# A change to a kernel

A Trainium2 kernel in raw Bass. Each change is traced through the code before it is run; then its result is given, and at the end why.

## The inputs

From the reference program:

~~~python
kernel_name = 'mk_adaln_ffn_d2_seqx_r8_b0f2a8'
~~~

The reference program's inputs, by name, type and shape:

~~~text
x: float32 [128, 32, 512]
itok_B_0_15: int32 [128]
itok_B_0_30: int32 [128]
L0_cond_weights: float32 [16, 32, 32]
L0_ffn_W_base: float32 [512, 512]
L0_ffn_b_base: float32 [512]
L0_ffn_enc0: float32 [32, 512]
L0_ffn_enc1: float32 [8, 512]
L0_ffn_coefs0: float32 [3, 512, 32]
L0_ffn_coefs1: float32 [3, 512, 8]
L0_ffn_mask0: bool [3, 512, 32]
L0_ffn_mask1: bool [3, 512, 8]
L1_cond_weights: float32 [32, 32, 32]
L1_ffn_kernel: bool [512, 512]
L1_ffn_scale: float32 []
~~~

## The kernel

This version passes the check below.

~~~python
from contextlib import ExitStack
import numpy as np
import concourse.bass as bass
from concourse import mybir
from concourse.bass import IndirectOffsetOnAxis
P = 128
SAMPLES, C, T = 128, 32, 512
PER_TILE = P // C
TILES = SAMPLES // PER_TILE
CHUNKS = T // P
KINDS0, KINDS1 = 16, 32
EXPERTS, R0, R1 = 3, 32, 8
R = R0 + R1
HALF = T // 2 + 1
SCALING = 16.0 / 32.0
LAYERS = 2
RING = 3
FIRST_MIX = 2
MIDDLE = TILES - 2
def fourier_basis():
    t = np.arange(HALF, dtype=np.float64)
    f = np.empty((T, HALF), np.float64)
    f[0] = 1.0 / np.sqrt(T)
    for k in range(1, (T - 1) // 2 + 1):
        angle = 2.0 * np.pi * ((k * t) % T) / T
        f[2 * k - 1] = np.sqrt(2.0 / T) * np.cos(angle)
        f[2 * k] = np.sqrt(2.0 / T) * np.sin(angle)
        f[2 * k, t * 2 % T == 0] = 0.0
    f[T - 1] = np.where(t % 2 == 0, 1.0, -1.0) / np.sqrt(T)
    return np.ascontiguousarray(f.reshape(P, CHUNKS // 2, 2, HALF).transpose(2, 0, 1, 3).astype(np.float32))
def build(nc, x, kinds_in, mix0, w_base, b_base, enc, coefs, masks,
          mix1, sign_bits, scale, basis, out):
    f32, f32r, u8 = mybir.dt.float32, mybir.dt.float32r, mybir.dt.uint8
    i32, u32 = mybir.dt.int32, mybir.dt.uint32
    ALU, ACT = mybir.AluOpType, mybir.ActivationFunctionType
    bf16 = mybir.dt.bfloat16
    x_tiles = x.rearrange("(n s) c t -> n (s c) t", s=PER_TILE)
    out_tiles = out.rearrange("(n s) c t -> n (s c) t", s=PER_TILE)
    mix_rows = [mix.rearrange("k c d -> (k c) d") for mix in (mix0, mix1)]
    ctx = ExitStack()
    with ctx:
        def sb(name, shape, dt):
            return ctx.enter_context(nc.sbuf_tensor(name, shape, dt))
        def bank(name):
            return ctx.enter_context(nc.psum_tensor(name, [P, T], f32))
        def sem(name):
            return ctx.enter_context(nc.semaphore(name))
        kinds = sb("kinds", [P, TILES, LAYERS], i32)
        channel = sb("channel", [P, 1], i32)
        partition = sb("partition", [P, 1], i32)
        row_of = sb("row_of", [P, TILES, LAYERS], i32)
        row_now = sb("row_now", [P, RING, LAYERS], i32)
        gathered = sb("gathered", [P, RING, LAYERS, C], f32)
        blocks = sb("blocks", [P, RING, LAYERS, P], f32)
        idle = sb("idle", [P, T], bf16)
        w_sb = sb("w_sb", [P, CHUNKS, T], f32)
        basis_sb = sb("basis_sb", [P, 2, CHUNKS // 2, HALF], f32)
        coefs_sb = sb("coefs_sb", [P, EXPERTS, CHUNKS * R], f32)
        masks_sb = sb("masks_sb", [P, EXPERTS, CHUNKS * R], u8)
        masked = sb("masked", [P, EXPERTS, CHUNKS * R], f32)
        pair = sb("pair", [P, CHUNKS * R], f32)
        decode = sb("decode", [P, CHUNKS, P], f32)
        enc_sb = sb("enc_sb", [P, T], f32)
        odd_part = sb("odd_part", [P, HALF], f32)
        mirrored = sb("mirrored", [P, HALF], f32)
        constant2 = sb("constant2", [P, 1], f32)
        spectrum = sb("spectrum", [P, T], f32)
        bits_sb = sb("bits_sb", [P, CHUNKS, T], u8)
        a_high = sb("a_high", [P, CHUNKS, T], f32r)
        a_low = sb("a_low", [P, CHUNKS, T], f32r)
        b_sign = sb("b_sign", [P, CHUNKS, T], f32r)
        ident = sb("ident", [P, P], f32)
        bias = sb("bias", [P, T], f32)
        scale_sb = sb("scale_sb", [P, 1], f32)
        warm = sb("warm", [P, 1], f32)
        x_in = sb("x_in", [P, RING, T], f32)
        x1 = sb("x1", [P, RING, T], f32)
        y0_high = sb("y0_high", [P, T], f32r)
        y0_low = sb("y0_low", [P, T], f32r)
        y1_high = sb("y1_high", [P, T], f32r)
        y1_low = sb("y1_low", [P, T], f32r)
        y0_ps, y1_ps, f0_ps, f1_ps = bank("y0_ps"), bank("y1_ps"), bank("f0_ps"), bank("f1_ps")
        a_ps = [bank(f"a_ps{k}") for k in range(CHUNKS)]
        halves = [slice(half * T // 2, (half + 1) * T // 2) for half in range(2)]
        end_ps = [a_ps[half][:, 0:T // 2] for half in range(2)]
        mirror_sides = [slice(0, HALF), slice(HALF, T)]
        odd_ps, even_ps = y1_ps[:, 0:HALF], f1_ps[:, 0:HALF]
        kinds_loaded, partition_ready, channel_ready, row_of_ready = (
            sem("kinds_loaded"), sem("partition_ready"), sem("channel_ready"), sem("row_of_ready"))
        blocks_zero, idle_zero = sem("blocks_zero"), sem("idle_zero")
        w_loaded = [sem(f"w_loaded{half}") for half in range(2)]
        basis_loaded = [sem(f"basis_loaded{parity}") for parity in range(2)]
        coefs_loaded, masks_loaded = sem("coefs_loaded"), sem("masks_loaded")
        enc_loaded, bits_loaded, bias_loaded, scale_loaded = (
            sem("enc_loaded"), sem("bits_loaded"), sem("bias_loaded"), sem("scale_loaded"))
        ident_zero, ident_ready = sem("ident_zero"), sem("ident_ready")
        masked_ready, pair_ready, decode_ready = sem("masked_ready"), sem("pair_ready"), sem("decode_ready")
        enc_zero, decode_zero = sem("enc_zero"), sem("decode_zero")
        odd_done, even_done, odd_ready = sem("odd_done"), sem("even_done"), sem("odd_ready")
        constant_ready, mirrored_ready, spectrum_ready = sem("constant_ready"), sem("mirrored_ready"), sem("spectrum_ready")
        a_done, a_high_ready, a_low_ready, b_ready = sem("a_done"), sem("a_high_ready"), sem("a_low_ready"), sem("b_ready")
        x_loaded = [sem(f"x_loaded{s}") for s in range(RING)]
        stored = [sem(f"stored{s}") for s in range(RING)]
        rows_gathered = [sem(f"rows_gathered{s}") for s in range(RING)]
        rows_named = sem("rows_named")
        expanded = sem("expanded")
        ended = sem("ended")
        biased = sem("biased")
        mixed0, y0_high_ready, y0_low_ready, fed0, x1_ready = (
            sem("mixed0"), sem("y0_high_ready"), sem("y0_low_ready"), sem("fed0"), sem("x1_ready"))
        mixed1, y1_high_ready, y1_low_ready, fed1, out_ready = (
            sem("mixed1"), sem("y1_high_ready"), sem("y1_low_ready"), sem("fed1"), sem("out_ready"))
        block = ctx.enter_context(nc.Block())
        def load_w(queue, half):
            part = slice(2 * half, 2 * half + 2)
            queue.dma_start(w_sb[:, part, :], w_base.rearrange("(c p) d -> p c d", p=P)[:, part, :]).then_inc(w_loaded[half], 16)
        @block.sync
        def _(sp):
            sp.dma_start(coefs_sb[:, :, :], coefs).then_inc(coefs_loaded, 16)
            sp.dma_start(basis_sb[:, 1], basis[1]).then_inc(basis_loaded[1], 16)
            load_w(sp, 0)
            sp.wait_ge(enc_zero, 1)
            sp.dma_start(enc_sb[0:R, :], enc).then_inc(enc_loaded, 16)
            sp.dma_start(bias[:, :], b_base.partition_broadcast(P)).then_inc(bias_loaded, 16)
            sp.dma_start(x_in[:, 1, :], x_tiles[1]).then_inc(x_loaded[1], 16)
            sp.dma_start(bits_sb[:, :, :], sign_bits.rearrange("(c p) f -> p c f", p=P)).then_inc(bits_loaded, 16)
            sp.dma_start(scale_sb[:, :], scale.partition_broadcast(P)).then_inc(scale_loaded, 16)
            sp.dma_start(x_in[:, 2, :], x_tiles[2]).then_inc(x_loaded[2], 16)
            def load(tile, slot):
                sp.wait_ge(mixed0, tile - RING + 1)
                sp.wait_ge(biased, tile - RING + 1)
                sp.dma_start(x_in[:, slot, :], x_tiles[bass.ds(tile, 1)].rearrange("a p t -> (a p) t")
                             ).then_inc(x_loaded[slot], 16)
            def store(tile, slot):
                sp.wait_ge(out_ready, tile + 1)
                sp.dma_start(out_tiles[bass.ds(tile, 1)].rearrange("a p t -> (a p) t"), x1[:, slot, :]
                             ).then_inc(stored[slot], 16)
            looped = (TILES - RING) // RING * RING
            with sp.Fori(0, looped, RING) as base:
                for u in range(RING):
                    load(base + u + RING, u)
                    store(base + u, u)
            for tile in range(looped, TILES - 1):
                if tile + RING < TILES:
                    load(tile + RING, tile % RING)
                store(tile, tile % RING)
            for half, columns in enumerate(halves):
                sp.wait_ge(out_ready, TILES + half)
                sp.dma_start(out_tiles[TILES - 1][:, columns], x1[:, (TILES - 1) % RING, columns]).then_inc(ended, 16)
            for slot in range(RING):
                sp.wait_ge(stored[slot], 16 * len(range(slot, TILES - 1, RING)))
            sp.wait_ge(ended, 32)
        @block.gpsimd
        def _(pool):
            nc.gpsimd.iota(partition[:, :], pattern=[[0, 1]], base=0, channel_multiplier=1).then_inc(partition_ready, 1)
            nc.gpsimd.memset(ident[:, :], 0.0).then_inc(ident_zero, 1)
            pool.wait_ge(ident_zero, 1)
            nc.gpsimd.affine_select(out=ident[:, :], in_=ident[:, :], compare_op=ALU.not_equal, fill=1.0, base=0,
                                    pattern=[[-1, P]], channel_multiplier=1).then_inc(ident_ready, 1)
            nc.gpsimd.memset(enc_sb[:, :], 0.0).then_inc(enc_zero, 1)
            def gather(rows, slot):
                for layer in range(LAYERS):
                    nc.gpsimd.indirect_dma_start(gathered[:, slot, layer, :], None, mix_rows[layer],
                                                 IndirectOffsetOnAxis(rows[:, layer:layer + 1].bitcast(u32), 0)
                                                 ).then_inc(rows_gathered[slot], 16)
            def add_bias(slot, turn):
                pool.wait_ge(x_loaded[slot], 16 * turn + 16)
                nc.gpsimd.tensor_tensor(out=x1[:, slot, :], in0=x_in[:, slot, :], in1=bias[:, :],
                                        op=ALU.add).then_inc(biased, 1)
            def name_rows(tile, slot):
                nc.gpsimd.tensor_copy(row_now[:, slot, :], row_of[:, bass.ds(tile, 1), :].rearrange("p a l -> p (a l)")
                                      ).then_inc(rows_named, 1)
            def prepare(tile, slot, turn, recycled=True, more=True):
                if more:
                    pool.wait_ge(expanded, PER_TILE * (tile + 1))
                    name_rows(tile + RING, slot)
                    pool.wait_ge(rows_named, tile + 1)
                if recycled:
                    pool.wait_ge(stored[slot], 16 * turn)
                add_bias(slot, turn)
                if more:
                    gather(row_now[:, slot, :], slot)
            pool.wait_ge(row_of_ready, 1)
            gather(row_of[:, 0, :], 0)
            for slot in range(1, RING):
                gather(row_of[:, slot, :], slot)
            pool.wait_ge(bias_loaded, 16)
            for slot in range(RING):
                prepare(slot, slot, 0, recycled=False)
            with pool.Fori(1, TILES // RING - 1) as turn:
                for slot in range(RING):
                    prepare(turn * RING + slot, slot, turn)
            for tile in range((TILES // RING - 1) * RING, TILES):
                prepare(tile, tile % RING, tile // RING, more=(tile + RING < TILES))
        @block.scalar
        def _(act):
            act.dma_start(kinds[:, :, :], kinds_in).then_inc(kinds_loaded, 16)
            act.dma_start(masks_sb[:, :, :], masks).then_inc(masks_loaded, 16)
            act.dma_start(basis_sb[:, 0], basis[0]).then_inc(basis_loaded[0], 16)
            load_w(act, 1)
            act.dma_start(x_in[:, 0, :], x_tiles[0]).then_inc(x_loaded[0], 16)
            act.wait_ge(idle_zero, 1)
            nc.scalar.activation(warm[:, :], idle[:, 0:1], ACT.Copy)
            def expand(slot, turn):
                act.wait_ge(rows_gathered[slot], 16 * LAYERS * (turn + 1))
                for j in range(PER_TILE):
                    part = slice(j * C, (j + 1) * C)
                    nc.scalar.activation(blocks[part, slot, :, part], gathered[part, slot, :, :], ACT.Copy).then_inc(expanded, 1)
            act.wait_ge(odd_done, 1)
            nc.scalar.activation(odd_part[:, :], odd_ps, ACT.Copy, scale=SCALING).then_inc(odd_ready, 1)
            act.wait_ge(blocks_zero, 1)
            expand(0, 0)
            def high0(count):
                act.wait_ge(mixed0, count)
                nc.scalar.activation(y0_high[:, :], y0_ps[:, :], ACT.Copy).then_inc(y0_high_ready, 1)
            def high1(count):
                act.wait_ge(mixed1, count)
                nc.scalar.activation(y1_high[:, :], y1_ps[:, :], ACT.Copy).then_inc(y1_high_ready, 1)
            for k in range(CHUNKS):
                if k == FIRST_MIX:
                    high0(1)
                act.wait_ge(a_done, k + 1)
                nc.scalar.activation(a_high[:, k, :], a_ps[k][:, :], ACT.Copy).then_inc(a_high_ready, 1)
            expand(1, 0)
            expand(2, 0)
            high0(2)
            with act.Fori(0, MIDDLE // RING - 1) as turn:
                for u in range(RING):
                    high1(turn * RING + u + 1)
                    expand(u, turn + 1)
                    high0(turn * RING + u + 3)
            for tile in range(MIDDLE - RING, MIDDLE):
                high1(tile + 1)
                if tile + RING < TILES:
                    expand(tile % RING, tile // RING + 1)
                high0(tile + 3)
            high1(TILES - 1)
            high1(TILES)
        @block.vector
        def _(dve):
            nc.vector.memset(idle[:, :], 0.0).then_inc(idle_zero, 1)
            nc.vector.memset(blocks[:, :, :, :], 0.0).then_inc(blocks_zero, 1)
            nc.vector.memset(decode[:, :, :], 0.0).then_inc(decode_zero, 1)
            dve.wait_ge(partition_ready, 1)
            nc.vector.tensor_scalar(channel[:, :], partition[:, :], C - 1, None, ALU.bitwise_and).then_inc(channel_ready, 1)
            dve.wait_ge(channel_ready, 1)
            dve.wait_ge(kinds_loaded, 16)
            nc.vector.tensor_scalar(row_of[:, :, :], kinds[:, :, :], float(C), channel[:, :], ALU.mult, ALU.add).then_inc(row_of_ready, 1)
            dve.wait_ge(coefs_loaded, 16)
            dve.wait_ge(masks_loaded, 16)
            nc.vector.tensor_tensor(out=masked[:, :, :], in0=coefs_sb[:, :, :], in1=masks_sb[:, :, :], op=ALU.mult).then_inc(masked_ready, 1)
            dve.wait_ge(masked_ready, 1)
            nc.vector.tensor_tensor(out=pair[:, :], in0=masked[:, 0, :], in1=masked[:, 1, :], op=ALU.add).then_inc(pair_ready, 1)
            dve.wait_ge(pair_ready, 1)
            dve.wait_ge(decode_zero, 1)
            for first, rank, at in ((0, R0, 0), (CHUNKS * R0, R1, R0)):
                part = slice(first, first + CHUNKS * rank)
                nc.vector.tensor_tensor(out=decode[:, :, at:at + rank], in0=pair[:, part].rearrange("p (q r) -> p q r", r=rank),
                                        in1=masked[:, 2, part].rearrange("p (q r) -> p q r", r=rank), op=ALU.add).then_inc(decode_ready, 1)
            dve.wait_ge(odd_ready, 1)
            nc.vector.tensor_scalar(constant2[:, :], odd_part[:, 0:1], 2.0, None, ALU.mult).then_inc(constant_ready, 1)
            dve.wait_ge(constant_ready, 1)
            nc.vector.tensor_scalar(mirrored[:, :], odd_part[:, :], -1.0, constant2[:, :], ALU.mult, ALU.add).then_inc(mirrored_ready, 1)
            dve.wait_ge(mirrored_ready, 1)
            dve.wait_ge(even_done, 1)
            nc.vector.scalar_tensor_tensor(out=spectrum[:, 0:HALF], in0=even_ps, scalar=SCALING, in1=odd_part[:, :],
                                           op0=ALU.mult, op1=ALU.add).then_inc(spectrum_ready, 1)
            nc.vector.scalar_tensor_tensor(out=spectrum[:, T - 1:HALF - 1:-1], in0=even_ps[:, 1:HALF - 1], scalar=SCALING,
                                           in1=mirrored[:, 1:HALF - 1], op0=ALU.mult, op1=ALU.add).then_inc(spectrum_ready, 1)
            def low0(count):
                dve.wait_ge(y0_high_ready, count)
                nc.vector.tensor_tensor(out=y0_low[:, :], in0=y0_ps[:, :], in1=y0_high[:, :].bitcast(f32),
                                        op=ALU.subtract).then_inc(y0_low_ready, 1)
            def low1(count):
                dve.wait_ge(y1_high_ready, count)
                nc.vector.tensor_tensor(out=y1_low[:, :], in0=y1_ps[:, :], in1=y1_high[:, :].bitcast(f32),
                                        op=ALU.subtract).then_inc(y1_low_ready, 1)
            def residual0(slot, count):
                dve.wait_ge(biased, count)
                dve.wait_ge(fed0, count)
                nc.vector.tensor_tensor(out=x1[:, slot, :], in0=f0_ps[:, :], in1=x1[:, slot, :],
                                        op=ALU.add).then_inc(x1_ready, 1)
            def residual1(slot, count):
                dve.wait_ge(fed1, count)
                nc.vector.scalar_tensor_tensor(out=x1[:, slot, :], in0=f1_ps[:, :], scalar=scale_sb[:, 0:1],
                                               in1=x1[:, slot, :], op0=ALU.mult, op1=ALU.add).then_inc(out_ready, 1)
            for k in range(CHUNKS):
                if k == FIRST_MIX:
                    low0(1)
                dve.wait_ge(a_high_ready, k + 1)
                nc.vector.tensor_tensor(out=a_low[:, k, :], in0=a_ps[k][:, :], in1=a_high[:, k, :].bitcast(f32),
                                        op=ALU.subtract).then_inc(a_low_ready, 1)
            residual0(0, 1)
            dve.wait_ge(bits_loaded, 16)
            nc.vector.tensor_scalar(b_sign[:, :, :], bits_sb[:, :, :], 2.0, -1.0, ALU.mult, ALU.add).then_inc(b_ready, 1)
            low0(2)
            dve.wait_ge(scale_loaded, 16)
            with dve.Fori(1, 1 + MIDDLE, RING) as base:
                for u in range(RING):
                    low1(base + u)
                    residual0((1 + u) % RING, base + u + 1)
                    low0(base + u + 2)
                    residual1(u, base + u)
            low1(TILES - 1)
            residual0((TILES - 1) % RING, TILES)
            dve.wait_ge(fed1, TILES - 1)
            low1(TILES)
            residual1((TILES - 2) % RING, TILES - 1)
            for half, columns in enumerate(halves):
                dve.wait_ge(fed1, TILES + half)
                nc.vector.scalar_tensor_tensor(out=x1[:, (TILES - 1) % RING, columns], in0=end_ps[half], scalar=scale_sb[:, 0:1],
                                               in1=x1[:, (TILES - 1) % RING, columns], op0=ALU.mult, op1=ALU.add).then_inc(out_ready, 1)
        @block.tensor
        def _(pe):
            pe.wait_ge(idle_zero, 1)
            def warm_up(count):
                for _ in range(count):
                    nc.tensor.matmul(f0_ps[:, :], idle[:, 0:P], idle[:, :], start=True, stop=True)
            def turn_w(half):
                pe.wait_ge(w_loaded[half], 16)
                for k in range(CHUNKS):
                    for c in (2 * half, 2 * half + 1):
                        nc.tensor.matmul(a_ps[k][:, c * P:(c + 1) * P], w_sb[:, c, k * P:(k + 1) * P], ident[:, :],
                                         start=(c == 0), stop=False, is_transpose=True, skip_group_check=True)
            warm_up(18)
            pe.wait_ge(decode_ready, 2)
            for parity, to, done in ((0, odd_ps, odd_done), (1, even_ps, even_done)):
                pe.wait_ge(basis_loaded[parity], 16)
                for n in range(CHUNKS // 2):
                    last = nc.tensor.matmul(to, decode[:, 2 * n + parity, :], basis_sb[:, parity, n, :],
                                            start=(n == 0), stop=(n == CHUNKS // 2 - 1))
                last.then_inc(done, 1)
            def mix(to, of, slot, layer):
                for k in range(CHUNKS):
                    last = nc.tensor.matmul(to[:, k * P:(k + 1) * P], of[:, k * P:(k + 1) * P],
                                            blocks[:, slot, layer, :], start=True, stop=True)
                return last
            def mix0_tile(tile, slot, turn):
                pe.wait_ge(x_loaded[slot], 16 * turn + 16)
                pe.wait_ge(expanded, PER_TILE * (tile + 1))
                mix(y0_ps, x_in[:, slot, :], slot, 0).then_inc(mixed0, 1)
            def mix1_tile(tile, slot):
                pe.wait_ge(x1_ready, tile + 1)
                mix(y1_ps, x1[:, slot, :], slot, 1).then_inc(mixed1, 1)
            def feed0(count, first=False):
                pe.wait_ge(y0_high_ready, count)
                def high(k):
                    if first:
                        pe.wait_ge(a_low_ready, k + 1)
                    for a in (a_high, a_low):
                        last = nc.tensor.matmul(f0_ps[:, :], y0_high[:, k * P:(k + 1) * P], a[:, k, :],
                                                start=(k == 0 and a is a_high), stop=(k == CHUNKS - 1 and a is a_low))
                    return last
                for k in range(CHUNKS - 1):
                    high(k)
                pe.wait_ge(y0_low_ready, count)
                if first:
                    pe.wait_ge(a_high_ready, CHUNKS)
                for k in range(CHUNKS):
                    nc.tensor.matmul(f0_ps[:, :], y0_low[:, k * P:(k + 1) * P], a_high[:, k, :], start=False, stop=False)
                high(CHUNKS - 1).then_inc(fed0, 1)
            def feed1_high(count, to=f1_ps[:, :], columns=slice(0, T)):
                pe.wait_ge(y1_high_ready, count)
                for k in range(CHUNKS):
                    nc.tensor.matmul(to, y1_high[:, k * P:(k + 1) * P], b_sign[:, k, columns], start=(k == 0), stop=False)
            def feed1_low(count, to=f1_ps[:, :], columns=slice(0, T)):
                pe.wait_ge(y1_low_ready, count)
                for k in range(CHUNKS):
                    last = nc.tensor.matmul(to, y1_low[:, k * P:(k + 1) * P], b_sign[:, k, columns],
                                            start=False, stop=(k == CHUNKS - 1))
                last.then_inc(fed1, 1)
            pe.wait_ge(ident_ready, 1)
            turn_w(0)
            turn_w(1)
            pe.wait_ge(enc_loaded, 16)
            for k in range(CHUNKS):
                if k == FIRST_MIX:
                    mix0_tile(0, 0, 0)
                for n, columns in enumerate(mirror_sides if k == 0 else [slice(0, T)]):
                    if k == 0:
                        pe.wait_ge(spectrum_ready, n + 1)
                    last = nc.tensor.matmul(a_ps[k][:, columns], enc_sb[:, k * P:(k + 1) * P], spectrum[:, columns],
                                            start=False, stop=True, skip_group_check=True)
                last.then_inc(a_done, 1)
            feed0(1, first=True)
            mix0_tile(1, 1, 0)
            def step(tile, u, turn, first=False):
                mix1_tile(tile - 1, u % RING)
                feed0(tile + 1)
                mix0_tile(tile + 1, (u + 2) % RING, turn)
                if first:
                    pe.wait_ge(b_ready, 1)
                else:
                    pe.wait_ge(out_ready, tile - 1)
                feed1_high(tile)
                feed1_low(tile)
            for u in range(RING):
                step(1 + u, u, (2 + u) // RING, first=(u == 0))
            with pe.Fori(1, MIDDLE // RING) as turn:
                for u in range(RING):
                    step(turn * RING + 1 + u, u, turn + (2 + u) // RING)
            mix1_tile(TILES - 2, (TILES - 2) % RING)
            feed0(TILES)
            pe.wait_ge(out_ready, TILES - 2)
            feed1_high(TILES - 1)
            mix1_tile(TILES - 1, (TILES - 1) % RING)
            feed1_low(TILES - 1)
            for half in range(2):
                feed1_high(TILES, end_ps[half], halves[half])
            for half in range(2):
                feed1_low(TILES, end_ps[half], halves[half])
INPUTS = ["x", "kinds", "L0_cond_weights", "L0_ffn_W_base", "L0_ffn_b_base", "enc", "coefs", "masks",
          "L1_cond_weights", "L1_ffn_kernel", "L1_ffn_scale"]
def by_partition(per_rank0, per_rank1):
    sides = [np.asarray(a).reshape(EXPERTS, P, -1) for a in (per_rank0, per_rank1)]
    return np.concatenate(sides, axis=2).transpose(1, 0, 2)
def kinds_by_partition(kind0, kind1):
    both = np.stack([np.asarray(k).reshape(TILES, PER_TILE) for k in (kind0, kind1)], axis=2)
    return np.repeat(both.transpose(1, 0, 2), C, axis=0)
def kernel(**inputs):
    import concourse.bacc as bacc
    from concourse.bass_utils import run_bass_kernel_spmd
    nc = bacc.Bacc("TRN2", target_bir_lowering=False, num_devices=1)
    inputs["kinds"] = kinds_by_partition(inputs["itok_B_0_15"], inputs["itok_B_0_30"])
    inputs["enc"] = np.concatenate([inputs["L0_ffn_enc0"], inputs["L0_ffn_enc1"]])
    inputs["coefs"] = by_partition(inputs["L0_ffn_coefs0"], inputs["L0_ffn_coefs1"])
    inputs["masks"] = by_partition(inputs["L0_ffn_mask0"], inputs["L0_ffn_mask1"])
    arrays = {name: np.ascontiguousarray(inputs[name]) for name in INPUTS}
    arrays["fourier_basis"] = fourier_basis()
    args = [nc.dram_tensor(f"in_{name}", a.shape, mybir.dt.from_np(a.dtype), kind="ExternalInput").ap()
            for name, a in arrays.items()]
    out = nc.dram_tensor("out_x", (SAMPLES, C, T), mybir.dt.float32, kind="ExternalOutput").ap()
    build(nc, *args, out)
    result = run_bass_kernel_spmd(nc, [{f"in_{name}": a for name, a in arrays.items()}], core_ids=[0])
    return result.results[0]["out_x"]
~~~

## The check

Each version is built for the chip and then run in the instruction-level simulator with its race detector on. The run must end, and the outputs must be finite and agree with the reference within bounds. A version can fail by a data race, a semaphore race, a deadlock, NaN or inf, wrong values, a read of memory that it has not written, or a refusal by the build. The simulator fills memory that was never written with NaN and refuses most reads of bytes that still belong to an earlier tile.

## Change 1, to the kernel above

~~~diff
--- before.py
+++ after.py
@@ -11,23 +11,24 @@
 KINDS0, KINDS1 = 16, 32
 EXPERTS, R0, R1 = 3, 32, 8
 R = R0 + R1
-HALF = T // 2 + 1
+HALF = T // 2
+QUARTER = T // 4 + 1
+ENC_LOW = P // 2
 SCALING = 16.0 / 32.0
 LAYERS = 2
 RING = 3
 FIRST_MIX = 2
 MIDDLE = TILES - 2
 def fourier_basis():
-    t = np.arange(HALF, dtype=np.float64)
-    f = np.empty((T, HALF), np.float64)
+    t = np.arange(QUARTER, dtype=np.float64)
+    f = np.empty((T, QUARTER), np.float64)
     f[0] = 1.0 / np.sqrt(T)
     for k in range(1, (T - 1) // 2 + 1):
         angle = 2.0 * np.pi * ((k * t) % T) / T
         f[2 * k - 1] = np.sqrt(2.0 / T) * np.cos(angle)
         f[2 * k] = np.sqrt(2.0 / T) * np.sin(angle)
-        f[2 * k, t * 2 % T == 0] = 0.0
     f[T - 1] = np.where(t % 2 == 0, 1.0, -1.0) / np.sqrt(T)
-    return np.ascontiguousarray(f.reshape(P, CHUNKS // 2, 2, HALF).transpose(2, 0, 1, 3).astype(np.float32))
+    return np.ascontiguousarray(f.reshape(P, CHUNKS, QUARTER).astype(np.float32))
 def build(nc, x, kinds_in, mix0, w_base, b_base, enc, coefs, masks,
           mix1, sign_bits, scale, basis, out):
     f32, f32r, u8 = mybir.dt.float32, mybir.dt.float32r, mybir.dt.uint8
@@ -54,17 +55,19 @@
         blocks = sb("blocks", [P, RING, LAYERS, P], f32)
         idle = sb("idle", [P, T], bf16)
         w_sb = sb("w_sb", [P, CHUNKS, T], f32)
-        basis_sb = sb("basis_sb", [P, 2, CHUNKS // 2, HALF], f32)
-        coefs_sb = sb("coefs_sb", [P, EXPERTS, CHUNKS * R], f32)
-        masks_sb = sb("masks_sb", [P, EXPERTS, CHUNKS * R], u8)
-        masked = sb("masked", [P, EXPERTS, CHUNKS * R], f32)
-        pair = sb("pair", [P, CHUNKS * R], f32)
-        decode = sb("decode", [P, CHUNKS, P], f32)
+        basis_sb = sb("basis_sb", [P, CHUNKS, QUARTER], f32)
+        coefs_sb = sb("coefs_sb", [P, EXPERTS, CHUNKS, R], f32)
+        masks_sb = sb("masks_sb", [P, EXPERTS, CHUNKS, R], u8)
+        masked = sb("masked", [P, EXPERTS, CHUNKS, R], f32)
+        pair = sb("pair", [P, CHUNKS, R], f32)
+        decode = sb("decode", [P, CHUNKS + 2, 2, ENC_LOW], f32)
         enc_sb = sb("enc_sb", [P, T], f32)
-        odd_part = sb("odd_part", [P, HALF], f32)
-        mirrored = sb("mirrored", [P, HALF], f32)
+        enc_parts = sb("enc_parts", [P, T], f32r)
         constant2 = sb("constant2", [P, 1], f32)
+        sines = sb("sines", [P, 2, QUARTER], f32)
         spectrum = sb("spectrum", [P, T], f32)
+        spectrum_high = sb("spectrum_high", [P, T], f32r)
+        spectrum_low = sb("spectrum_low", [P, T], f32r)
         bits_sb = sb("bits_sb", [P, CHUNKS, T], u8)
         a_high = sb("a_high", [P, CHUNKS, T], f32r)
         a_low = sb("a_low", [P, CHUNKS, T], f32r)
@@ -83,21 +86,24 @@
         a_ps = [bank(f"a_ps{k}") for k in range(CHUNKS)]
         halves = [slice(half * T // 2, (half + 1) * T // 2) for half in range(2)]
         end_ps = [a_ps[half][:, 0:T // 2] for half in range(2)]
-        mirror_sides = [slice(0, HALF), slice(HALF, T)]
-        odd_ps, even_ps = y1_ps[:, 0:HALF], f1_ps[:, 0:HALF]
+        sine_ps = [y1_ps[:, n * HALF:n * HALF + QUARTER] for n in range(2)]
+        cosine_ps = [f1_ps[:, n * HALF:n * HALF + QUARTER] for n in range(2)]
         kinds_loaded, partition_ready, channel_ready, row_of_ready = (
             sem("kinds_loaded"), sem("partition_ready"), sem("channel_ready"), sem("row_of_ready"))
         blocks_zero, idle_zero = sem("blocks_zero"), sem("idle_zero")
         w_loaded = [sem(f"w_loaded{half}") for half in range(2)]
-        basis_loaded = [sem(f"basis_loaded{parity}") for parity in range(2)]
+        basis_loaded = sem("basis_loaded")
         coefs_loaded, masks_loaded = sem("coefs_loaded"), sem("masks_loaded")
         enc_loaded, bits_loaded, bias_loaded, scale_loaded = (
             sem("enc_loaded"), sem("bits_loaded"), sem("bias_loaded"), sem("scale_loaded"))
         ident_zero, ident_ready = sem("ident_zero"), sem("ident_ready")
         masked_ready, pair_ready, decode_ready = sem("masked_ready"), sem("pair_ready"), sem("decode_ready")
         enc_zero, decode_zero = sem("enc_zero"), sem("decode_zero")
-        odd_done, even_done, odd_ready = sem("odd_done"), sem("even_done"), sem("odd_ready")
-        constant_ready, mirrored_ready, spectrum_ready = sem("constant_ready"), sem("mirrored_ready"), sem("spectrum_ready")
+        negated, sines_done, cosines_done, sines_ready = (
+            sem("negated"), sem("sines_done"), sem("cosines_done"), sem("sines_ready"))
+        constant_ready, quarters_ready = sem("constant_ready"), sem("quarters_ready")
+        enc_high_ready, enc_low_ready = sem("enc_high_ready"), sem("enc_low_ready")
+        spectrum_high_ready, spectrum_low_ready = sem("spectrum_high_ready"), sem("spectrum_low_ready")
         a_done, a_high_ready, a_low_ready, b_ready = sem("a_done"), sem("a_high_ready"), sem("a_low_ready"), sem("b_ready")
         x_loaded = [sem(f"x_loaded{s}") for s in range(RING)]
         stored = [sem(f"stored{s}") for s in range(RING)]
@@ -116,11 +122,9 @@
             queue.dma_start(w_sb[:, part, :], w_base.rearrange("(c p) d -> p c d", p=P)[:, part, :]).then_inc(w_loaded[half], 16)
         @block.sync
         def _(sp):
-            sp.dma_start(coefs_sb[:, :, :], coefs).then_inc(coefs_loaded, 16)
-            sp.dma_start(basis_sb[:, 1], basis[1]).then_inc(basis_loaded[1], 16)
+            sp.dma_start(coefs_sb[:, :, :, :], coefs).then_inc(coefs_loaded, 16)
+            sp.dma_start(basis_sb[:, :, :], basis).then_inc(basis_loaded, 16)
             load_w(sp, 0)
-            sp.wait_ge(enc_zero, 1)
-            sp.dma_start(enc_sb[0:R, :], enc).then_inc(enc_loaded, 16)
             sp.dma_start(bias[:, :], b_base.partition_broadcast(P)).then_inc(bias_loaded, 16)
             sp.dma_start(x_in[:, 1, :], x_tiles[1]).then_inc(x_loaded[1], 16)
             sp.dma_start(bits_sb[:, :, :], sign_bits.rearrange("(c p) f -> p c f", p=P)).then_inc(bits_loaded, 16)
@@ -152,12 +156,12 @@
             sp.wait_ge(ended, 32)
         @block.gpsimd
         def _(pool):
+            nc.gpsimd.memset(enc_sb[:, :], 0.0).then_inc(enc_zero, 1)
             nc.gpsimd.iota(partition[:, :], pattern=[[0, 1]], base=0, channel_multiplier=1).then_inc(partition_ready, 1)
             nc.gpsimd.memset(ident[:, :], 0.0).then_inc(ident_zero, 1)
             pool.wait_ge(ident_zero, 1)
             nc.gpsimd.affine_select(out=ident[:, :], in_=ident[:, :], compare_op=ALU.not_equal, fill=1.0, base=0,
                                     pattern=[[-1, P]], channel_multiplier=1).then_inc(ident_ready, 1)
-            nc.gpsimd.memset(enc_sb[:, :], 0.0).then_inc(enc_zero, 1)
             def gather(rows, slot):
                 for layer in range(LAYERS):
                     nc.gpsimd.indirect_dma_start(gathered[:, slot, layer, :], None, mix_rows[layer],
@@ -194,9 +198,11 @@
                 prepare(tile, tile % RING, tile // RING, more=(tile + RING < TILES))
         @block.scalar
         def _(act):
+            act.dma_start(masks_sb[:, :, :, :], masks).then_inc(masks_loaded, 16)
             act.dma_start(kinds[:, :, :], kinds_in).then_inc(kinds_loaded, 16)
-            act.dma_start(masks_sb[:, :, :], masks).then_inc(masks_loaded, 16)
-            act.dma_start(basis_sb[:, 0], basis[0]).then_inc(basis_loaded[0], 16)
+            act.wait_ge(enc_zero, 1)
+            for first in (0, ENC_LOW):
+                act.dma_start(enc_sb[first:first + R, :], enc).then_inc(enc_loaded, 16)
             load_w(act, 1)
             act.dma_start(x_in[:, 0, :], x_tiles[0]).then_inc(x_loaded[0], 16)
             act.wait_ge(idle_zero, 1)
@@ -206,8 +212,16 @@
                 for j in range(PER_TILE):
                     part = slice(j * C, (j + 1) * C)
                     nc.scalar.activation(blocks[part, slot, :, part], gathered[part, slot, :, :], ACT.Copy).then_inc(expanded, 1)
-            act.wait_ge(odd_done, 1)
-            nc.scalar.activation(odd_part[:, :], odd_ps, ACT.Copy, scale=SCALING).then_inc(odd_ready, 1)
+            def spectrum_side(half):
+                act.wait_ge(quarters_ready, 2 * half + 2)
+                nc.scalar.activation(spectrum_high[:, halves[half]], spectrum[:, halves[half]], ACT.Copy, scale=SCALING
+                                     ).then_inc(spectrum_high_ready, 1)
+            act.wait_ge(sines_done, 2)
+            nc.scalar.activation(sines[:, :, :], y1_ps[:, :].rearrange("p (n t) -> p n t", n=2)[:, :, 0:QUARTER], ACT.Copy).then_inc(sines_ready, 1)
+            act.wait_ge(enc_loaded, 32)
+            nc.scalar.activation(enc_parts[:, :], enc_sb[:, :], ACT.Copy).then_inc(enc_high_ready, 1)
+            spectrum_side(0)
+            spectrum_side(1)
             act.wait_ge(blocks_zero, 1)
             expand(0, 0)
             def high0(count):
@@ -239,34 +253,44 @@
         @block.vector
         def _(dve):
             nc.vector.memset(idle[:, :], 0.0).then_inc(idle_zero, 1)
-            nc.vector.memset(blocks[:, :, :, :], 0.0).then_inc(blocks_zero, 1)
-            nc.vector.memset(decode[:, :, :], 0.0).then_inc(decode_zero, 1)
+            nc.vector.memset(decode[:, :, :, :], 0.0).then_inc(decode_zero, 1)
             dve.wait_ge(partition_ready, 1)
             nc.vector.tensor_scalar(channel[:, :], partition[:, :], C - 1, None, ALU.bitwise_and).then_inc(channel_ready, 1)
+            dve.wait_ge(coefs_loaded, 16)
+            dve.wait_ge(masks_loaded, 16)
+            nc.vector.tensor_tensor(out=masked[:, :, :, :], in0=coefs_sb[:, :, :, :], in1=masks_sb[:, :, :, :], op=ALU.mult).then_inc(masked_ready, 1)
+            dve.wait_ge(masked_ready, 1)
+            nc.vector.tensor_tensor(out=pair[:, :, :], in0=masked[:, 0, :, :], in1=masked[:, 1, :, :], op=ALU.add).then_inc(pair_ready, 1)
+            dve.wait_ge(pair_ready, 1)
+            dve.wait_ge(decode_zero, 1)
+            nc.vector.tensor_tensor(out=decode[:, 0:CHUNKS, 0, 0:R], in0=pair[:, :, :], in1=masked[:, 2, :, :], op=ALU.add).then_inc(decode_ready, 1)
+            nc.vector.tensor_tensor(out=decode[:, 0:CHUNKS, 1, 0:R], in0=pair[:, :, :], in1=masked[:, 2, :, :], op=ALU.add).then_inc(decode_ready, 1)
+            dve.wait_ge(decode_ready, 2)
+            nc.vector.tensor_scalar(decode[:, CHUNKS:, :, 0:R], decode[:, 1:3, :, 0:R], -1.0, None, ALU.mult).then_inc(negated, 1)
             dve.wait_ge(channel_ready, 1)
             dve.wait_ge(kinds_loaded, 16)
             nc.vector.tensor_scalar(row_of[:, :, :], kinds[:, :, :], float(C), channel[:, :], ALU.mult, ALU.add).then_inc(row_of_ready, 1)
-            dve.wait_ge(coefs_loaded, 16)
-            dve.wait_ge(masks_loaded, 16)
-            nc.vector.tensor_tensor(out=masked[:, :, :], in0=coefs_sb[:, :, :], in1=masks_sb[:, :, :], op=ALU.mult).then_inc(masked_ready, 1)
-            dve.wait_ge(masked_ready, 1)
-            nc.vector.tensor_tensor(out=pair[:, :], in0=masked[:, 0, :], in1=masked[:, 1, :], op=ALU.add).then_inc(pair_ready, 1)
-            dve.wait_ge(pair_ready, 1)
-            dve.wait_ge(decode_zero, 1)
-            for first, rank, at in ((0, R0, 0), (CHUNKS * R0, R1, R0)):
-                part = slice(first, first + CHUNKS * rank)
-                nc.vector.tensor_tensor(out=decode[:, :, at:at + rank], in0=pair[:, part].rearrange("p (q r) -> p q r", r=rank),
-                                        in1=masked[:, 2, part].rearrange("p (q r) -> p q r", r=rank), op=ALU.add).then_inc(decode_ready, 1)
-            dve.wait_ge(odd_ready, 1)
-            nc.vector.tensor_scalar(constant2[:, :], odd_part[:, 0:1], 2.0, None, ALU.mult).then_inc(constant_ready, 1)
+            nc.vector.memset(blocks[:, :, :, :], 0.0).then_inc(blocks_zero, 1)
+            dve.wait_ge(sines_ready, 1)
+            nc.vector.tensor_scalar(constant2[:, :], sines[:, 0, 0:1], 2.0, None, ALU.mult).then_inc(constant_ready, 1)
             dve.wait_ge(constant_ready, 1)
-            nc.vector.tensor_scalar(mirrored[:, :], odd_part[:, :], -1.0, constant2[:, :], ALU.mult, ALU.add).then_inc(mirrored_ready, 1)
-            dve.wait_ge(mirrored_ready, 1)
-            dve.wait_ge(even_done, 1)
-            nc.vector.scalar_tensor_tensor(out=spectrum[:, 0:HALF], in0=even_ps, scalar=SCALING, in1=odd_part[:, :],
-                                           op0=ALU.mult, op1=ALU.add).then_inc(spectrum_ready, 1)
-            nc.vector.scalar_tensor_tensor(out=spectrum[:, T - 1:HALF - 1:-1], in0=even_ps[:, 1:HALF - 1], scalar=SCALING,
-                                           in1=mirrored[:, 1:HALF - 1], op0=ALU.mult, op1=ALU.add).then_inc(spectrum_ready, 1)
+            dve.wait_ge(cosines_done, 1)
+            nc.vector.tensor_tensor(out=spectrum[:, 0:QUARTER], in0=cosine_ps[0], in1=sines[:, 0, :], op=ALU.add).then_inc(quarters_ready, 1)
+            dve.wait_ge(cosines_done, 2)
+            nc.vector.scalar_tensor_tensor(out=spectrum[:, HALF:QUARTER - 1:-1], in0=cosine_ps[1][:, 0:QUARTER - 1], scalar=constant2[:, :],
+                                           in1=sines[:, 1, 0:QUARTER - 1], op0=ALU.add, op1=ALU.subtract).then_inc(quarters_ready, 1)
+            nc.vector.tensor_tensor(out=spectrum[:, HALF + 1:HALF + QUARTER], in0=cosine_ps[1][:, 1:QUARTER], in1=sines[:, 1, 1:QUARTER],
+                                    op=ALU.add).then_inc(quarters_ready, 1)
+            nc.vector.scalar_tensor_tensor(out=spectrum[:, T - 1:HALF + QUARTER - 1:-1], in0=cosine_ps[0][:, 1:QUARTER - 1], scalar=constant2[:, :],
+                                           in1=sines[:, 0, 1:QUARTER - 1], op0=ALU.add, op1=ALU.subtract).then_inc(quarters_ready, 1)
+            dve.wait_ge(enc_high_ready, 1)
+            nc.vector.tensor_tensor(out=enc_parts[ENC_LOW:, :], in0=enc_sb[ENC_LOW:, :], in1=enc_parts[ENC_LOW:, :].bitcast(f32),
+                                    op=ALU.subtract).then_inc(enc_low_ready, 1)
+            for half, columns in enumerate(halves):
+                dve.wait_ge(spectrum_high_ready, half + 1)
+                nc.vector.scalar_tensor_tensor(out=spectrum_low[:, columns], in0=spectrum[:, columns], scalar=SCALING,
+                                               in1=spectrum_high[:, columns].bitcast(f32), op0=ALU.mult, op1=ALU.subtract
+                                               ).then_inc(spectrum_low_ready, 1)
             def low0(count):
                 dve.wait_ge(y0_high_ready, count)
                 nc.vector.tensor_tensor(out=y0_low[:, :], in0=y0_ps[:, :], in1=y0_high[:, :].bitcast(f32),
@@ -322,14 +346,18 @@
                     for c in (2 * half, 2 * half + 1):
                         nc.tensor.matmul(a_ps[k][:, c * P:(c + 1) * P], w_sb[:, c, k * P:(k + 1) * P], ident[:, :],
                                          start=(c == 0), stop=False, is_transpose=True, skip_group_check=True)
-            warm_up(18)
+            warm_up(13)
             pe.wait_ge(decode_ready, 2)
-            for parity, to, done in ((0, odd_ps, odd_done), (1, even_ps, even_done)):
-                pe.wait_ge(basis_loaded[parity], 16)
-                for n in range(CHUNKS // 2):
-                    last = nc.tensor.matmul(to, decode[:, 2 * n + parity, :], basis_sb[:, parity, n, :],
-                                            start=(n == 0), stop=(n == CHUNKS // 2 - 1))
-                last.then_inc(done, 1)
+            pe.wait_ge(basis_loaded, 16)
+            def of_basis(to, first, second):
+                nc.tensor.matmul(to, decode[:, first, :, :], basis_sb[:, first, :], start=True, stop=False)
+                return nc.tensor.matmul(to, decode[:, second, :, :], basis_sb[:, (1, 2)[second - CHUNKS] if second >= CHUNKS else second, :],
+                                        start=False, stop=True)
+            of_basis(sine_ps[0], 0, 2).then_inc(sines_done, 1)
+            pe.wait_ge(negated, 1)
+            of_basis(sine_ps[1], 0, 5).then_inc(sines_done, 1)
+            of_basis(cosine_ps[0], 3, 1).then_inc(cosines_done, 1)
+            of_basis(cosine_ps[1], 3, 4).then_inc(cosines_done, 1)
             def mix(to, of, slot, layer):
                 for k in range(CHUNKS):
                     last = nc.tensor.matmul(to[:, k * P:(k + 1) * P], of[:, k * P:(k + 1) * P],
@@ -372,14 +400,20 @@
             pe.wait_ge(ident_ready, 1)
             turn_w(0)
             turn_w(1)
-            pe.wait_ge(enc_loaded, 16)
+            pe.wait_ge(enc_low_ready, 1)
             for k in range(CHUNKS):
                 if k == FIRST_MIX:
                     mix0_tile(0, 0, 0)
-                for n, columns in enumerate(mirror_sides if k == 0 else [slice(0, T)]):
+                rows = slice(k * P, (k + 1) * P)
+                for n, columns in enumerate(halves if k == 0 else [slice(0, T)]):
                     if k == 0:
-                        pe.wait_ge(spectrum_ready, n + 1)
-                    last = nc.tensor.matmul(a_ps[k][:, columns], enc_sb[:, k * P:(k + 1) * P], spectrum[:, columns],
+                        pe.wait_ge(spectrum_high_ready, n + 1)
+                    nc.tensor.matmul(a_ps[k][:, columns], enc_parts[:, rows], spectrum_high[:, columns],
+                                     start=False, stop=False, skip_group_check=True)
+                for n, columns in enumerate(halves if k == 0 else [slice(0, T)]):
+                    if k == 0:
+                        pe.wait_ge(spectrum_low_ready, n + 1)
+                    last = nc.tensor.matmul(a_ps[k][:, columns], enc_parts[0:ENC_LOW, rows], spectrum_low[0:ENC_LOW, columns],
                                             start=False, stop=True, skip_group_check=True)
                 last.then_inc(a_done, 1)
             feed0(1, first=True)
@@ -412,8 +446,8 @@
 INPUTS = ["x", "kinds", "L0_cond_weights", "L0_ffn_W_base", "L0_ffn_b_base", "enc", "coefs", "masks",
           "L1_cond_weights", "L1_ffn_kernel", "L1_ffn_scale"]
 def by_partition(per_rank0, per_rank1):
-    sides = [np.asarray(a).reshape(EXPERTS, P, -1) for a in (per_rank0, per_rank1)]
-    return np.concatenate(sides, axis=2).transpose(1, 0, 2)
+    both = np.concatenate([np.asarray(per_rank0), np.asarray(per_rank1)], axis=2)
+    return both.reshape(EXPERTS, P, CHUNKS, R).transpose(1, 0, 2, 3)
 def kinds_by_partition(kind0, kind1):
     both = np.stack([np.asarray(k).reshape(TILES, PER_TILE) for k in (kind0, kind1)], axis=2)
     return np.repeat(both.transpose(1, 0, 2), C, axis=0)
~~~

### Trace

1. Hunks in order.
- Constants and `fourier_basis`: `HALF` 257 to 256, `QUARTER` = 129, `ENC_LOW` = 64; basis becomes [128, 4, 129].
- Buffers: `basis_sb`, `coefs_sb`, `masks_sb`, `masked`, `pair`, `decode` ([P, 6, 2, 64]) reshaped; `enc_parts`, `sines`, `spectrum_high`, `spectrum_low` new; `odd_part`, `mirrored` gone.
- PSUM views: `sine_ps` are columns 0:129 and 256:385 of `y1_ps`; `cosine_ps` the same columns of `f1_ps`.
- Semaphores: `negated`, `sines_done`, `cosines_done`, `sines_ready`, `quarters_ready` and the high/low ones replace the odd/even ones.
- Queues: sync loses the enc load; gpsimd zeroes `enc_sb` first; scalar loads enc twice, then copies sines, enc and spectrum sides.
- Vector: reordered, negated decode, four quarters, low parts.
- Tensor: `warm_up(13)`, four `of_basis` pairs, split enc matmuls.
- Host: `by_partition` interleaves ranks.

2. Is the quarter algebra right? Row r = 4p + c. Chunk 0 holds the constant and even sines, chunk 1 odd cosines, chunk 2 odd sines, chunk 3 even cosines with the Nyquist row 511. Call them A, B, C, D. `sine_ps[0]` = A+C. `of_basis(sine_ps[1], 0, 5)` uses decode 5 = minus chunk 2 and basis `(1, 2)[1]` = 2, so A−C. Cosines give D+B and D−B.
At 256−t the value is 2·const − A + C + D − B, which is `cosine_ps[1]` + `constant2` − `sines[:, 1]`. At 256+t it is the sum of the second pair. At 512−t it is `cosine_ps[0]` + `constant2` − `sines[:, 0]`. `sines[:, 0, 0:1]` is the bare constant, as sin 0 = 0. All agree.

3. Do the slices tile 512 columns? 0:129 has 129. `HALF:QUARTER - 1:-1` is 256 down to 129, 128 elements against 0:128. 257:385 is 128 against 1:129. 511 down to 385 is 127 against 1:128. The total is 512, no gap. Half 0 (0:256) waits for `quarters_ready` 2, half 1 (256:512) for 4; column 256 comes from quarter 2, so both are covered.

4. Are the layouts consistent? `by_partition` concatenates to (3, 512, 40) and reshapes to (3, 128, 4, 40), matching 4p + c and the [P, 3, 4, 40] tiles. Enc rows are 32 then 8, the same order. Decode columns 0:40 and 64:104 carry the values, the rest zero: `decode_zero` is waited on before the writes that raise `decode_ready`, so PE sees both. The stationary operand has 2×64 = 128 columns along the partition, contiguous.

5. Is the enc split right? Partitions 0:64 of `enc_parts` are the rounded value, 64:128 are overwritten with `enc_sb` minus it after `enc_high_ready`. Against duplicated spectrum rows the K = 128 matmul gives high·high + low·high; `enc_parts[0:ENC_LOW, rows]` with `spectrum_low[0:ENC_LOW, columns]` adds high·low. Scaling 0.5 appears once in each spectrum part. Only low·low is dropped, which is tiny. The VectorE operands start at partition 64 together, so no quadrant mismatch arises.

6. Who writes `enc_sb` before it is read? gpsimd's memset raises `enc_zero`; scalar waits for it before its two DMAs; `act.wait_ge(enc_loaded, 32)` is the total of both, so no partial count can satisfy it. VectorE's read follows through `enc_high_ready`. Closed.

7. Can the queues block one another? Scalar waits for `sines_done` 2, which needs `negated` from VectorE, raised before VectorE's `sines_ready` wait. VectorE needs `kinds_loaded`, issued by scalar after masks. Scalar then raises `enc_high_ready` before waiting for `quarters_ready` 2, and VectorE raises all four quarters before waiting for `enc_high_ready`. `blocks_zero` is raised before the `sines_ready` wait. PE's `w_loaded[1]` was queued by scalar before any PE wait. No cycle.

8. Two groups now share a bank: does the second start spoil the first? `of_basis(sine_ps[0], 0, 2)` is finished when `of_basis(sine_ps[1], 0, 5)` clears bits. The Trainium skill's page on PSUM says bits are cleared, not data, so the finished columns keep their sums. The values survive.

9. Who reads `y1_ps` meanwhile? ScalarE only after `act.wait_ge(sines_done, 2)`, when both groups are complete. The next PE write there is `mix1_tile`, far behind the spectrum chain. Clean.

10. Who reads `f1_ps`? PE runs
`of_basis(cosine_ps[0], 3, 1).then_inc(cosines_done, 1)`
`of_basis(cosine_ps[1], 3, 4).then_inc(cosines_done, 1)`
with no wait between. VectorE does `dve.wait_ge(cosines_done, 1)` and then reads `in0=cosine_ps[0]`, columns 0:129 of `f1_ps`, on all 128 partitions. At value 1 the second pair is just starting: it writes columns 256:385 of the same 2 KiB bank (bytes 1024 to 1540), in all four quadrants. Does another wait order them? VectorE's earlier wait is `sines_ready`, which descends from `sines_done` 2, raised before either cosine pair. `dve.wait_ge(cosines_done, 2)` stands after this read. PE's next wait on anything is `ident_ready`, later than the writes. So neither order holds.

11. Do disjoint columns rescue it? The PSUM page says a TensorE write and a VectorE read in one bank and quadrant collide even at disjoint columns, and that guarding must go by bank and quadrant. In the old code `odd_ps` and `even_ps` each had a bank and were read after their last matmul; `end_ps` halves lie in two banks. This is the first place where a bank is read with a write to it still pending.

12. Could timing keep them apart? Both sides start from `sines_done` 2: PE runs two fp32 pairs, while ScalarE copies 258 columns and VectorE does one tiny op before its read. These lengths are comparable, so an overlap is plausible; either way no semaphore orders the pair.

13. Remaining places: the second cosine read waits for 2; `spectrum_low` waits for each high half; PE waits `enc_low_ready`, both high and both low halves before `a_done`. f1's later writer, `feed1_high`, follows these reads through `a_done`. Nothing else opens.

14. Weighing: arithmetic, shapes, semaphore counts and queue order hold. The one fault is the unordered VectorE read of `cosine_ps[0]` against the PE write of `cosine_ps[1]` in bank `f1_ps`. The forecast is a PSUM bank conflict reported as a data race; the doubt is only whether the detector judges by bank or by bytes.

Verdict before the run: it fails with a data race (chance of passing: 17 in 100).

### Result

The version failed with a data race.

~~~text
PsumBankConflict: PSUM bank conflict (core 0): DVE READ(f1_ps) and the earlier PE WRITE(f1_ps) both use PSUM bank 3, partitions 0-31, and nothing orders them: the earlier instruction is PE instruction #21 and engine DVE is only synchronized with PE instructions through #19.
Prior Instruction I-575 :  PE Matmult out=[dt.float32@f1_ps_set+256:[[512, 128], [1, 129]]] in=[dt.float32@basis_sb_set+129:[[516, 128], [1, 129]], dt.float32@decode_set+512:[[768, 128], [1, 128]]] start_tensor_calc=False stop_tensor_calc=True tile_size=(128, 128) tile_position=(0, 0)  update:S[cosines_done]++1
Current Instruction I-464 : DVE TensorTensor wait:S[cosines_done]>=1 out=[dt.float32@spectrum_set:[[512, 128], [1, 129]]] in=[dt.float32@f1_ps_set:[[512, 128], [1, 129]], dt.float32@sines_set:[[258, 128], [1, 129]]] op=AluOpType.add  update:S[quarters_ready]++1
~~~

## Trying a fix

Step 10 found this: PE #21, the last matmul into `cosine_ps[1]` (`f1_ps_set+256`, bank 3), is unordered with VectorE's read of `cosine_ps[0]`, since `cosines_done>=1` synchronizes DVE only through #19. Both cosine pairs must finish before the first read; a count of 2 supplies that order.

~~~diff
--- before.py
+++ after.py
@@ -275,7 +275,6 @@
             nc.vector.tensor_scalar(constant2[:, :], sines[:, 0, 0:1], 2.0, None, ALU.mult).then_inc(constant_ready, 1)
             dve.wait_ge(constant_ready, 1)
-            dve.wait_ge(cosines_done, 1)
+            dve.wait_ge(cosines_done, 2)
             nc.vector.tensor_tensor(out=spectrum[:, 0:QUARTER], in0=cosine_ps[0], in1=sines[:, 0, :], op=ALU.add).then_inc(quarters_ready, 1)
-            dve.wait_ge(cosines_done, 2)
             nc.vector.scalar_tensor_tensor(out=spectrum[:, HALF:QUARTER - 1:-1], in0=cosine_ps[1][:, 0:QUARTER - 1], scalar=constant2[:, :],
                                            in1=sines[:, 1, 0:QUARTER - 1], op0=ALU.add, op1=ALU.subtract).then_inc(quarters_ready, 1)
~~~

The first read of `f1_ps` now follows both increments of `cosines_done`, so all four cosine matmuls are complete, and the three later reads stand behind the same wait. PE raises both increments without waiting for anything that VectorE does after `negated`, so no cycle arises. `y1_ps` is already guarded by count 2. What remains is a fault that the first one hid, perhaps in the split enc matmuls or their accuracy; none shows in the code, so a pass is likely. Chance of passing: 90 in 100.

The patched version passed the check.

The run confirms that a count of 2 before the first read closes the reported fault; the patched version was not run on a chip. The patch cures it and gives up the overlap of the first quarter's read with the second cosine pair. "Both cosine pairs must finish before the first read" holds only while they share a bank: placing `cosine_ps[1]` in `f0_ps`, free between the warm-ups and `feed0`, would by the code remove the conflict too. Even in one bank, PE could instead hold the second pair back until the first read is done. Holding the second pair back was not run.

## Why change 1 failed

The rule that decides comes from the Trainium skill's page on PSUM: two engines conflict by bank and 32-partition quadrant, not by column. Before the change `odd_ps` and `even_ps` lay in separate banks, and each was read after its last matmul.

A chip would be harmed whenever the two accesses overlap: the page measures a TensorE write against a VectorE read in one bank and quadrant as `PSUM_COLLISION`, with wrong data read. Whether they overlap here was not measured.

The trace in hindsight. Step 10 decided it by asking what PE still writes in `f1_ps` once `cosines_done` is 1, and by ruling out `sines_ready` and the later wait for 2. Step 11 supplied the bank rule. The result settles the doubt of step 14: the detector judges by bank, since the columns it reports are disjoint. Step 12's comparison of lengths is an estimate that was not measured; the report needed only the missing order. The patched version's pass bears out step 13, which found nothing else open.

To carry over. When a change packs two matmul groups into different columns of one PSUM bank, on partitions of the same quadrants, check that each VectorE or ScalarE read of the first group is ordered against every matmul of the second: the read waits for the last of them, or they wait for the read. Collisions go by bank and quadrant, not by column.
